# A change to a kernel

A Trainium2 kernel in Tile for eight cores. Each change is traced through the code before it is run; then its result is given, and at the end why.

## The inputs

From the reference program:

~~~python
kernel_name = 'mk_prb_d1_jaxref_r8_7e4c6c'
~~~

The reference program's inputs, by name, type and shape, before any split over the cores:

~~~text
L0_attn_hidden_states: bfloat16 [4, 1024, 128]
L0_attn_Wq: bfloat16 [1024, 128]
L0_attn_Wk: bfloat16 [1024, 128]
L0_attn_Wv: bfloat16 [1024, 128]
L0_attn_Wa: bfloat16 [16, 128]
L0_attn_ba: bfloat16 [16]
L0_attn_Wb: bfloat16 [16, 128]
L0_attn_bb: bfloat16 [16]
L0_attn_conv_q_w: bfloat16 [1024, 1, 4]
L0_attn_conv_q_b: bfloat16 [1024]
L0_attn_conv_k_w: bfloat16 [1024, 1, 4]
L0_attn_conv_k_b: bfloat16 [1024]
L0_attn_conv_v_w: bfloat16 [1024, 1, 4]
L0_attn_conv_v_b: bfloat16 [1024]
L0_attn_Wg: bfloat16 [1024, 128]
L0_attn_bg: bfloat16 [1024]
L0_attn_Wo: bfloat16 [128, 1024]
L0_ffn_gate_w: bfloat16 [128, 8]
L0_ffn_gate_b: bfloat16 [8]
L0_ffn_w1: bfloat16 [8, 128, 512]
L0_ffn_b1: bfloat16 [8, 512]
L0_ffn_w2: bfloat16 [8, 512, 128]
L0_ffn_b2: bfloat16 [8, 128]
~~~

## The kernel

This version passes the check below.

~~~python
from concourse import mybir
import concourse.bass as bass
from concourse.kernels.custom_comms.mesh import tile_mesh_allgather_device
F32 = mybir.dt.float32
BF = mybir.dt.bfloat16
ALU = mybir.AluOpType
ACTF = mybir.ActivationFunctionType
AX = mybir.AxisListType
GROUP = [list(range(8))]
NEG = -30000.0
def input_shard_spec():
    b = ("core_a", "core_b")
    spec = {"L0_attn_hidden_states": (b, None, None), "L0_attn_Wo": (None, "hbm")}
    for n in ("Wq", "Wk", "Wv", "Wa", "Wb", "Wg"):
        spec["L0_attn_" + n] = ("hbm", None)
    for n in ("conv_q_w", "conv_k_w", "conv_v_w"):
        spec["L0_attn_" + n] = ("hbm", None, None)
    for n in ("conv_q_b", "conv_k_b", "conv_v_b", "bg", "ba", "bb"):
        spec["L0_attn_" + n] = ("hbm",)
    spec["L0_ffn_w1"] = ("hbm", None, None)
    spec["L0_ffn_w2"] = ("hbm", None, None)
    spec["L0_ffn_b1"] = ("hbm", None)
    spec["L0_ffn_b2"] = ("hbm", None)
    return spec
def bc(ap, shape):
    return ap.to_broadcast(shape)
def kernel(tc, ins, outs):
    nc = tc.nc
    A = {k[8:]: v for k, v in ins.items() if k.startswith("L0_attn_")}
    M = {k[7:]: v for k, v in ins.items() if k.startswith("L0_ffn_")}
    out = outs[0]
    NT = 8
    pid = nc.vector.partition_id()
    import contextlib
    st = contextlib.ExitStack()
    with st:
        P = lambda name, bufs=1: st.enter_context(tc.sbuf_pool(name=name, bufs=bufs))
        cst = P("cst")
        per = P("per")
        wk = P("wk", 2)
        w1p = P("w1p", 1)
        dr = st.enter_context(tc.tile_pool(name="dr", bufs=1, space=bass.MemoryType.DRAM))
        ps = st.enter_context(tc.psum_pool(name="ps", bufs=1))
        NB = {"n": 3, "s": 3, "g": 2}
        def psum(shape, dt=F32, tag="g"):
            return ps.tile(shape, dt, name="ps_" + tag, tag=tag, bufs=NB[tag])
        V, S, G, T = nc.vector, nc.scalar, nc.gpsimd, nc.tensor
        x = per.tile([128, NT, 128], BF, name="x")
        nc.sync.dma_start(out=x[:], in_=A["hidden_states"][0].rearrange("(n p) d -> p n d", p=128))
        wrawt = per.tile([128, 4, 4, 128], BF, name="wrawt", tag="wraw")
        wraw = {}
        cw = {}
        for n in ("k", "v", "q"):
            cw[n] = per.tile([128, 4, 4], BF, name="cw" + n)
            (nc.scalar if n == "k" else nc.gpsimd).dma_start(out=cw[n][:], in_=A[f"conv_{n}_w"].rearrange("(t p) o k -> p t (o k)", p=128))
        for n in ("k", "v", "q", "g"):
            wraw[n] = wrawt[:, "kvqg".index(n)]
            eng = nc.sync if n in "vg" else nc.scalar
            eng.dma_start(out=wraw[n], in_=A["W" + n].rearrange("(t p) d -> p t d", p=128))
        ones = cst.tile([128, 512], BF, name="ones")
        V.memset(ones[:], 1.0)
        ident = cst.tile([128, 128], BF, name="ident")
        G.affine_select(ident[:], ones[:, 0:128], pattern=[[-1, 128]], compare_op=ALU.is_equal, fill=0.0, base=0, channel_multiplier=1)
        wab = per.tile([16, 128], BF, name="wab")
        nc.sync.dma_start(out=wab[0:8, :], in_=A["Wa"][:, :])
        nc.sync.dma_start(out=wab[8:16, :], in_=A["Wb"][:, :])
        bab = per.tile([1, 16], BF, name="bab")
        nc.sync.dma_start(out=bab[:, 0:8], in_=A["ba"][None, :])
        nc.sync.dma_start(out=bab[:, 8:16], in_=A["bb"][None, :])
        brow = per.tile([128, 2, 512], BF, name="brow")
        G.memset(brow[:], 0.0)
        nc.scalar.dma_start(out=brow[0:1, 0, :], in_=A["conv_k_b"][None, :])
        nc.scalar.dma_start(out=brow[0:1, 1, :], in_=A["conv_v_b"][None, :])
        gw = per.tile([128, 8], BF, name="gw")
        nc.sync.dma_start(out=gw[:], in_=M["gate_w"][:, :])
        gb = per.tile([1, 8], BF, name="gb")
        nc.sync.dma_start(out=gb[:], in_=M["gate_b"][None, :])
        wo = per.tile([128, 4, 128], BF, name="wo")
        nc.sync.dma_start(out=wo[:], in_=A["Wo"].rearrange("d (t c) -> d t c", c=128))
        bcol_b = per.tile([128, 2, 4], BF, name="bcol_b")
        nc.gpsimd.dma_start(out=bcol_b[:, 0, :], in_=A["conv_q_b"].rearrange("(t p) -> p t", p=128))
        nc.gpsimd.dma_start(out=bcol_b[:, 1, :], in_=A["bg"].rearrange("(t p) -> p t", p=128))
        mb1b = per.tile([128, 4, 4], BF, name="mb1b")
        nc.gpsimd.dma_start(out=mb1b[:], in_=M["b1"].rearrange("e (f p) -> p e f", p=128))
        mb2 = per.tile([4, 128], BF, name="mb2")
        nc.sync.dma_start(out=mb2[:], in_=M["b2"][:, :])
        mw = per.tile([128, 2, 2048], BF, name="mw", tag="mw")
        mw1 = mw[:, 0].rearrange("p (e f) -> p e f", e=4)
        mw2 = mw[:, 1].rearrange("p (e f d) -> p e f d", e=4, f=4)
        nc.sync.dma_start(out=mw1, in_=M["w1"].rearrange("e d f -> d e f"))
        nc.sync.dma_start(out=mw2, in_=M["w2"].rearrange("e (f p) d -> p e f d", p=128))
        blk = cst.tile([128, 128], BF, name="blk")
        G.memset(blk[:], 0.0)
        G.memset(blk[0:64, 0:64], 1.0)
        G.memset(blk[64:128, 64:128], 1.0)
        tri = cst.tile([128, 128], BF, name="tri")
        G.affine_select(tri[:], blk[:], pattern=[[1, 128]], compare_op=ALU.is_ge, fill=0.0, base=0, channel_multiplier=-1)
        strl = cst.tile([128, 128], BF, name="strl")
        G.affine_select(strl[:], blk[:], pattern=[[-1, 128]], compare_op=ALU.is_gt, fill=0.0, base=0, channel_multiplier=1)
        negm = cst.tile([128, 512], BF, name="negm")
        for i in range(4):
            G.tensor_scalar(negm[:, i * 128:(i + 1) * 128], tri[:], -NEG, NEG, ALU.mult, ALU.add)
        act = {"cls": None, "prev": [], "cur": []}
        def tab(cls, bi):
            if act["cls"] != cls:
                act["prev"], act["cur"], act["cls"] = act["cur"], [], cls
            for p in act["prev"]:
                tc.add_manual_dep(bi.ins, p.ins.name, mybir.DependencyInfo(mybir.DependencyClass.NoSync, mybir.DependencyReason.DATA), reason="act table phase")
            act["cur"].append(bi)
            return bi
        gates = {}
        def gate(key, bi):
            if key in gates:
                tc.add_manual_dep(bi.ins, gates[key].ins.name, mybir.DependencyInfo(mybir.DependencyClass.NoSync, mybir.DependencyReason.DATA), reason="order on one engine")
            return bi
        def rsqrt(dst, src, shape, nm):
            y = wk.tile(shape, F32, name="rs_y" + nm, bufs=1)
            t = wk.tile(shape, F32, name="rs_t" + nm, bufs=1)
            V.tensor_scalar(y[:].bitcast(mybir.dt.int32), src.bitcast(mybir.dt.int32), -0.5, 1597463007.0, ALU.mult, ALU.add)
            for it in range(3):
                V.tensor_tensor(t[:], y[:], y[:], ALU.mult)
                V.tensor_tensor(t[:], t[:], src, ALU.mult)
                V.tensor_scalar(t[:], t[:], -0.5, 1.5, ALU.mult, ALU.add)
                V.tensor_tensor(dst if it == 2 else y[:], y[:], t[:], ALU.mult)
        stats = wk.tile([128, NT, 6], F32, name="stats")
        mv = per.tile([128, NT, 2], F32, name="mv")
        for n in range(NT):
            V.bn_stats(stats[:, n, :], x[:, n, :])
            V.bn_aggr(mv[:, n, :], stats[:, n, :])
        rstd = per.tile([128, NT], F32, name="rstd")
        vpe = wk.tile([128, NT], F32, name="vpe")
        V.tensor_scalar(vpe[:], mv[:, :, 1], 1e-5, None, ALU.add)
        rsqrt(rstd[:], vpe[:], [128, NT], "l")
        xn = per.tile([128, NT, 128], BF, name="xn", tag="xn")
        xnT = per.tile([128, 3 + 1024], BF, name="xnT")
        V.memset(xnT[:, 0:3], 0.0)
        xT = per.tile([128, 1024], BF, name="xT", tag="xn")
        for hf in range(2):
            pt = psum([128, 4, 128], BF, "s")
            for n4 in range(4):
                n = hf * 4 + n4
                V.tensor_scalar(xn[:, n, :], x[:, n, :], mv[:, n, 0:1], rstd[:, n:n + 1], ALU.subtract, ALU.mult)
                T.transpose(pt[:, n4, :], xn[:, n, :], ident[:])
            V.tensor_copy(xnT[:, 3 + hf * 512:3 + hf * 512 + 512], pt[:].rearrange("p a b -> p (a b)"))
        wabT = per.tile([128, 16], BF, name="wabT")
        pt = psum([128, 16], BF, "g")
        T.transpose(pt[:], wab[:], ident[0:16, 0:16])
        V.tensor_copy(wabT[:], pt[:])
        pz = psum([128, NT, 16], F32, "g")
        for n in range(NT):
            T.matmul(pz[:, n, :], lhsT=xnT[:, 3 + n * 128:3 + (n + 1) * 128], rhs=wabT[:], start=(n == 0), stop=False, skip_group_check=True)
            T.matmul(pz[:, n, :], lhsT=ones[0:1, 0:128], rhs=bab[:], start=False, stop=True, skip_group_check=True)
        sp = per.tile([128, NT, 16], F32, name="sp")
        z = wk.tile([128, NT, 16], F32, name="z")
        V.tensor_scalar(z[:], pz[:], -1.0, None, ALU.mult)
        az = wk.tile([128, NT, 16], F32, name="az")
        S.activation(az[:], z[:], ACTF.Abs)
        tab("e0", S.activation(az[:], az[:], ACTF.Exp, scale=-1.0))
        tab("l0", S.activation(az[:], az[:], ACTF.Ln, bias=1.0))
        V.tensor_scalar(z[:], z[:], 0.0, None, ALU.max)
        V.tensor_tensor(sp[:], z[:], az[:], ALU.add)
        la = per.tile([128, NT, 8], BF, name="la")
        V.tensor_scalar(la[:], sp[:, :, 0:8], -1.0, None, ALU.mult)
        WTt = per.tile([128, 3, 4, 4, 128], BF, name="WTt", tag="wtt")
        WT = {}
        k_ = 0
        for n in ("k", "v", "q"):
            WT[n] = WTt[:, "kvq".index(n)]
            for ct in range(4):
                dg = wk.tile([128, 4, 128], BF, name="dg", tag="GB", bufs=4)
                V.tensor_tensor(dg[:], bc(ident[:, None, :], [128, 4, 128]), bc(cw[n][:, ct, :, None], [128, 4, 128]), ALU.mult)
                pw = psum([128, 4, 128], F32, "n")
                T.matmul(pw[:], lhsT=wraw[n][:, ct, :], rhs=dg[:], start=True, stop=True)
                if n == "v" and ct % 2:
                    V.tensor_copy(WT[n][:, :, ct, :], pw[:])
                else:
                    S.copy(WT[n][:, :, ct, :], pw[:])
                k_ += 1
        bcol = per.tile([128, 2, 4], F32, name="bcol")
        G.tensor_copy(bcol[:], bcol_b[:])
        mb1 = per.tile([128, 4, 4], F32, name="mb1")
        G.tensor_copy(mb1[:], mb1b[:])
        pg = psum([128, 2, 64], F32, "g")
        T.matmul(pg[:, 0, :], lhsT=tri[:], rhs=la[:].rearrange("p n h -> p (n h)"), start=True, stop=True)
        T.matmul(pg[:, 1, :], lhsT=strl[:], rhs=la[:].rearrange("p n h -> p (n h)"), start=True, stop=True)
        gam = per.tile([128, 2, NT, 8], F32, name="gam")
        tab("e1", S.activation(gam[:].rearrange("p a n h -> p a (n h)"), pg[:], ACTF.Exp))
        sqb = per.tile([128, NT, 8], F32, name="sqb")
        tab("e1", S.activation(sqb[:], sp[:, :, 8:16], ACTF.Exp, scale=-0.5))
        Kr = per.tile([128, NT, 512], BF, name="Kr")
        Vr = per.tile([128, NT, 512], BF, name="Vr")
        KQT = per.tile([128, 2, 4, 1024], BF, name="KQT")
        GT = per.tile([128, 4, 1024], BF, name="GT", tag="gt")
        yg = GT
        Krv = Kr[:].rearrange("p n (h d) -> p n h d", h=8)
        Vrv = Vr[:].rearrange("p n (h d) -> p n h d", h=8)
        ss = per.tile([128, NT, 8], F32, name="ss")
        rho = per.tile([128, NT, 8], F32, name="rho")
        xy = per.tile([128, 2, NT, 8], F32, name="xy")
        NH = 4
        Hbs = [per.tile([128, 4, 128], BF, name=f"Hb{i}") for i in range(NH)]
        Tec = per.tile([128, 32, 64], BF, name="Tec")
        TTec = per.tile([128, 32, 64], BF, name="TTec")
        TTe = per.tile([128, 32, 128], BF, name="TTe", tag="tte")
        Xf = [per.tile([128, 8, 128], BF, name=f"Xf{i}") for i in range(2)]
        X2f = [per.tile([128, 8, 128], BF, name=f"X2f{i}") for i in range(2)]
        TT2f = [per.tile([128, 8, 128], BF, name=f"TT2f{i}") for i in range(3)]
        AIT = per.tile([128, 32, 128], BF, name="AIT")
        PTs = [per.tile([128, 32, 128], BF, name="PT0", tag="pt0"), None]
        Es, GBs, tl, W2, cpts = {}, {}, {}, {}, {}
        def first(key, bi, done):
            if not done:
                gate(key, bi)
            return True
        def proj_kv(n, tg="n"):
            d = n < 4
            for j, w in enumerate(("k", "v")):
                pk = psum([128, 512], F32, tg)
                for k in range(4):
                    d = first("pk", T.matmul(pk[:], lhsT=xnT[:, n * 128 + k:n * 128 + k + 128], rhs=WT[w][:, k, :, :], start=(k == 0), stop=False), d)
                T.matmul(pk[:], lhsT=ones[:, 0:128], rhs=brow[:, j, :], start=False, stop=True)
                tab("s0", S.activation((Kr, Vr)[j][:, n, :], pk[:], ACTF.Silu))
                yield
        def proj_q(hf, tg="n"):
            d = hf == 0
            for ct in range(4):
                pq = psum([128, 512], F32, tg)
                for k in range(4):
                    d = first("pk", T.matmul(pq[:], lhsT=WT["q"][:, k, ct, :], rhs=xnT[:, hf * 512 + k:hf * 512 + k + 512], start=(k == 0), stop=(k == 3)), d)
                tab("s0", S.activation(KQT[:, 1, ct, hf * 512:hf * 512 + 512], pq[:], ACTF.Silu, bias=bcol[:, 0, ct:ct + 1]))
                yield
        def proj_g(tg="n"):
            d = False
            for ct in range(4):
                for hf in range(2):
                    pq = psum([128, 512], F32, tg)
                    d = first("pk", T.matmul(pq[:], lhsT=WgT[:, ct, :], rhs=xnT[:, 3 + hf * 512:3 + hf * 512 + 512], start=True, stop=True), d)
                    tab("s0", S.activation(GT[:, ct, hf * 512:hf * 512 + 512], pq[:], ACTF.Silu, bias=bcol[:, 1, ct:ct + 1]))
                    yield
        def ssq(n):
            key = "none" if n < 4 else "t0"
            ksq = wk.tile([128, 512], BF, name="ksq")
            if n < 4:
                S.activation(ksq[:], Kr[:, n], ACTF.Square)
            else:
                G.tensor_tensor(ksq[:], Kr[:, n], Kr[:, n], ALU.mult)
            gate(key, V.tensor_reduce(ss[:, n], ksq[:].rearrange("p (h d) -> p h d", h=8), AX.X, ALU.add))
            V.tensor_scalar(ss[:, n], ss[:, n], 1e-24, None, ALU.max)
            rsqrt(rho[:, n], ss[:, n], [128, 8], "k")
            V.tensor_tensor(rho[:, n], rho[:, n], sqb[:, n], ALU.mult)
            scale(V, Krv[:, n], Krv[:, n], rho[:, n])
            yield
        def scale(eng, dst, src, sc):
            return eng.tensor_tensor(dst, src, bc(sc[:, :, None], [128, 8, 64]), ALU.mult)
        def sumsq(which, n, sq):
            pq = psum([128, 8, 64], F32, "gs"[1 - which])
            for h in range(8):
                T.matmul(pq[:, h, :], lhsT=Es[n][:, h, :], rhs=sq[:, h, :], start=(h == 0), stop=True, skip_group_check=True)
            V.tensor_reduce(xy[:, which, n, :], pq[:], AX.X, ALU.max)
        def prepE(n, cls):
            le = wk.tile([128, 8, 128], BF, name="le", bufs=2)
            gates[f"le{n}"] = (V if n in (1, 3) else G).tensor_tensor(le[:], bc(tri[:, None, :], [128, 8, 128]), bc(la[:, n, :, None], [128, 8, 128]), ALU.mult)
            if n < 6:
                E = wk.tile([128, 8, 128], BF, name="E", bufs=5)
            else:
                E = wtb[:, 32 + (n - 6) * 8:40 + (n - 6) * 8, :]
            Es[n] = E
            for i in range(2):
                pe = psum([128, 512], F32, "g")
                T.matmul(pe[:], lhsT=strl[:], rhs=le[:, i * 4:i * 4 + 4, :], start=True, stop=False)
                T.matmul(pe[:], lhsT=ident[:], rhs=negm[:], start=False, stop=True)
                tab(cls, S.activation(E[:, i * 4:i * 4 + 4, :].rearrange("p a b -> p (a b)"), pe[:], ACTF.Exp))
            yield
            lx = wk.tile([128, 8, 64], BF, name="lx", bufs=1)
            gates[f"lx{n}"] = G.tensor_copy(lx[:], bc(la[:, n, :, None], [128, 8, 64]))
            pb = psum([128, 4, 128], F32, "g")
            for hp in range(4):
                T.matmul(pb[:, hp, :], lhsT=lx[:, 2 * hp:2 * hp + 2, :].rearrange("p r d -> p (r d)"), rhs=tri[:], start=True, stop=True)
            GBs[n] = wk.tile([128, 4, 128], BF, name="GB", tag="GB", bufs=4)
            tab(cls, S.activation(GBs[n][:], pb[:], ACTF.Exp))
            yield
        def prepK(n, tg):
            t0 = n * 128
            g0 = (n % 4) * 8
            E, PT = Es[n], PTs[n // 4]
            pt = psum([128, 4, 128], BF, tg)
            for hp in range(4):
                T.transpose(pt[:, hp, :], Kr[:, n, hp * 128:hp * 128 + 128], ident[:])
            S.copy(KQT[:, 0, :, t0:t0 + 128], pt[:])
            yield
            for j, dst in enumerate((AIT, PT)):
                for par in range(2):
                    rows = slice(par * 64, par * 64 + 64)
                    pm = psum([128, 4, 128], F32, tg)
                    for hp in range(4):
                        gates["pk" if n < 4 else "pk1"] = T.matmul(pm[:, hp, :], lhsT=KQT[rows, 0, hp, t0:t0 + 128], rhs=KQT[rows, j, hp, t0:t0 + 128], start=True, stop=True)
                    V.tensor_tensor(dst[:, g0 + par:g0 + 8:2, :], pm[:], E[:, par:8:2, :], ALU.mult)
                    yield
                if j == 0:
                    if n % 4 == 0:
                        cpts[n // 4] = wk.tile([128, 32, 32], BF, name="cpt", tag="cT", bufs=1)
                    for q in range(4):
                        r = slice(q * 32, q * 32 + 32)
                        V.tensor_copy(cpts[n // 4][r, g0:g0 + 8, :], AIT[r, g0:g0 + 8, q * 32:q * 32 + 32])
                    G.affine_select(AIT[:, g0:g0 + 8, :], AIT[:, g0:g0 + 8, :], pattern=[[0, 8], [-1, 128]], compare_op=ALU.not_equal, fill=1.0, base=0, channel_multiplier=1)
        def prepL(n):
            t0 = n * 128
            ksq = wk.tile([128, 8, 64], BF, name="ksq")
            gate(("t0", "t1")[n // 4], V.tensor_tensor(ksq[:], Krv[:, n], Krv[:, n], ALU.mult))
            sumsq(1, n, ksq)
            yield
            KG = wk.tile([128, 8, 64], BF, name="KG", bufs=4)
            Kt = wk.tile([128, 8, 64], BF, name="Kt", bufs=4)
            tl[n] = (KG, Kt)
            scale(G, KG[:], Krv[:, n], gam[:, 0, n])
            gate(("t0", "t1")[n // 4], scale(V, Vrv[:, n], Vrv[:, n], sqb[:, n]))
            scale(G, Kt[:], Krv[:, n], gam[:, 1, n])
            gate(("t0", "t1")[n // 4], V.tensor_tensor(KQT[:, 0, :, t0:t0 + 128], KQT[:, 1, :, t0:t0 + 128], GBs[n][:], ALU.mult))
            yield
        def t16(b):
            cpt = cpts[b]
            Ad = wk.tile([128, 33, 32], BF, name="Ad", tag="AT", bufs=1)
            V.transpose(Ad[:, 0:32, :], cpt[:].rearrange("p g t -> p t g"))
            yield
            Td = wk.tile([128, 33, 32], BF, name="Td", bufs=1)
            Tf = Td[:].rearrange("p a b -> p (a b)")
            G.memset(Td[:], 0.0)
            G.memset(Tf[:, 0:1024:33], 1.0)
            def diag16(t):
                return t[:].rearrange("p a b -> p (a b)").rearrange("p (b x) -> p b x", b=2)[:, :, 0:512].rearrange("p b (t s) -> p b t s", s=32)
            Tv, Av = diag16(Td), diag16(Ad)
            for r in range(15):
                m, w = 15 - r, r + 1
                tmp = wk.tile([128, 2, 15, 16], BF, name="tmp", bufs=2)
                V.tensor_tensor(tmp[:, :, 0:m, 0:w], bc(Av[:, :, r + 1:16, r:r + 1], [128, 2, m, w]), bc(Tv[:, :, r:r + 1, 0:w], [128, 2, m, w]), ALU.mult)
                V.tensor_tensor(Tv[:, :, r + 1:16, 0:w], Tv[:, :, r + 1:16, 0:w], tmp[:, :, 0:m, 0:w], ALU.subtract)
                if r % 2:
                    yield
            Tc = wk.tile([128, 32, 32], BF, name="Tc", tag="cT", bufs=1)
            TTc = wk.tile([128, 32, 32], BF, name="TTc", tag="AT", bufs=1)
            V.transpose(TTc[:].rearrange("p g t -> p t g"), Td[:, 0:32, :])
            V.transpose(Tc[:].rearrange("p g s -> p s g"), Td[:, 0:32, :].rearrange("p t s -> p s t"))
            for q in range(4):
                r = slice(q * 32, q * 32 + 32)
                cc_ = (q % 2) * 32
                gates[f"t{b}"] = V.tensor_copy(Tec[r, :, cc_:cc_ + 32], Tc[r, :, :])
                (S.copy if q % 2 else G.tensor_copy)(TTe[r, :, q * 32:q * 32 + 32], TTc[r, :, :])
            for q in range(4):
                r = slice(q * 32, q * 32 + 32)
                cc_ = (q % 2) * 32
                (S.copy if q % 2 else G.tensor_copy)(TTec[r, :, cc_:cc_ + 32], TTc[r, :, :])
            yield
        def newton(n):
            g0 = (n % 4) * 8
            Xc = wk.tile([128, 8, 64], BF, name="Xc", bufs=2)
            T1 = wk.tile([128, 8, 64], BF, name="T1c", bufs=2)
            TT1 = wk.tile([128, 8, 64], BF, name="TT1c", bufs=2)
            X, X2, TT2 = Xf[n % 2], X2f[n % 2], TT2f[n % 3]
            def mm(lhs, rhs):
                pp = psum([128, 8, 64], F32, "n")
                for g in range(8):
                    T.matmul(pp[:, g, :], lhsT=lhs[:, g, :], rhs=rhs[:, g, :], start=True, stop=True)
                return pp
            i2 = bc(ident2[:, None, :], [128, 8, 64])
            a, tec, ttec, tte = AIT[:, g0:g0 + 8], Tec[:, g0:g0 + 8], TTec[:, g0:g0 + 8], TTe[:, g0:g0 + 8]
            lo, hi = slice(0, 64), slice(64, 128)
            pp = mm(a, tec)
            V.tensor_tensor(Xc[:], i2, pp[:], ALU.subtract)
            yield
            for q in (lo, hi):
                G.tensor_copy(X[q, :, q], Xc[q])
            pp = mm(tte, Xc)
            S.copy(T1[:], pp[:])
            yield
            pp = mm(a, T1)
            for q in (lo, hi):
                V.tensor_tensor(X2[q, :, q], bc(ident2[q, None, :], [64, 8, 64]), pp[q], ALU.subtract)
            pp = mm(X, ttec)
            S.copy(TT1[:], pp[:])
            yield
            pp = mm(X2, TT1)
            for q in (lo, hi):
                S.copy(TT2[q, :, q], pp[q])
            yield
            pw = psum([128, 4, 128], F32, "n")
            KG = tl[n][0]
            for par in range(2):
                for hp in range(4):
                    T.matmul(pw[par * 64:par * 64 + 64, hp, :], lhsT=KG[:, 2 * hp + par, :], rhs=TT2[:, 2 * hp + par, :], start=(hp == 0), stop=True, skip_group_check=True)
            WKT = wk.tile([128, 4, 128], BF, name="WKT", bufs=4)
            S.activation(WKT[:], pw[:], ACTF.Copy, scale=-1.0)
            W2[n] = (WKT, TT2)
            yield
        def pair(ap):
            return ap.rearrange("p (h r) d -> p h (r d)", r=2)
        def scan(n):
            WKT, TT2 = W2[n]
            Kt, GB, PT = tl[n][1], GBs[n], PTs[n // 4]
            g0 = (n % 4) * 8
            t0 = n * 128
            U = wk.tile([128, 8, 64], BF, name="U", bufs=2)
            pu = psum([128, 8, 64], F32, "s")
            for h in range(8):
                T.matmul(pu[:, h, :], lhsT=TT2[:, h, :], rhs=Vrv[:, n, h, :], start=(h == 0), stop=False, skip_group_check=True)
            po = None
            first = True
            for cp in range(2):
                c = 2 * n + cp
                H0, H1 = Hbs[c % NH], Hbs[(c + 1) % NH]
                rows = slice(cp * 64, cp * 64 + 64)
                if c < 15:
                    dgm = wk.tile([128, 4, 128], BF, name="dgm", bufs=3)
                    gate("lx3", G.tensor_tensor(dgm[:], bc(ident[:, None, :], [128, 4, 128]), bc(GB[:, :, cp * 64 + 63:cp * 64 + 64], [128, 4, 128]), ALU.mult))
                for hp in range(4):
                    T.matmul(pair(pu[rows])[:, hp, :], lhsT=WKT[:, hp, cp * 64:cp * 64 + 64], rhs=H0[:, hp, :], start=False, stop=True, skip_group_check=True)
                V.tensor_copy(U[rows, 0:4, :], pu[rows, 0:4, :])
                S.copy(U[rows, 4:8, :], pu[rows, 4:8, :])
                yield
                if c < 15:
                    ph = psum([128, 4, 128], F32, "s")
                    for hp in range(4):
                        T.matmul(ph[:, hp, :], lhsT=dgm[:, hp, :], rhs=H0[:, hp, :], start=(hp == 0), stop=False, skip_group_check=True)
                    for hp in range(4):
                        T.matmul(ph[:, hp, :], lhsT=pair(Kt[rows])[:, hp], rhs=pair(U[rows])[:, hp], start=False, stop=True, skip_group_check=True)
                    V.tensor_copy(H1[0:64, :, 0:64], ph[0:64, :, 0:64])
                    S.copy(H1[64:128, :, 64:128], ph[64:128, :, 64:128])
                if po is None:
                    po = psum([128, 4, 128], F32, "s")
                for hp in range(4):
                    T.matmul(po[:, hp, cp * 64:cp * 64 + 64], lhsT=H0[:, hp, :], rhs=KQT[:, 0, hp, t0 + cp * 64:t0 + cp * 64 + 64], start=first, stop=False, skip_group_check=True)
                    first = False
                yield
            usq = wk.tile([128, 8, 64], BF, name="usq", bufs=1)
            S.activation(usq[:], pu[:], ACTF.Square)
            for hp in range(4):
                for par in range(2):
                    T.matmul(po[par * 64:par * 64 + 64, hp, :], lhsT=U[:, 2 * hp + par, :], rhs=PT[:, g0 + 2 * hp + par, :], start=False, stop=True, skip_group_check=True)
            V.tensor_tensor(yg[:, :, t0:t0 + 128], po[:], GT[:, :, t0:t0 + 128], ALU.mult)
            sumsq(0, n, usq)
            yield
        def sequential():
            for ct in range(4):
                for hf in range(2):
                    pq = psum([128, 512], F32, "g")
                    T.matmul(pq[:], lhsT=WgT[:, ct, :], rhs=xnT[:, 3 + hf * 512:3 + hf * 512 + 512], start=True, stop=True)
                    S.activation(GT[:, ct, hf * 512:hf * 512 + 512], pq[:], ACTF.Silu, bias=bcol[:, 1, ct:ct + 1])
            qd = dr.tile([1024, 512], BF, name="qd")
            kd = dr.tile([1024, 512], BF, name="kd")
            ad = dr.tile([1024, 8], F32, name="ad")
            aa = wk.tile([128, NT, 8], F32, name="aa", tag="sxy", bufs=1)
            S.activation(aa[:], sp[:, :, 0:8], ACTF.Exp, scale=-1.0)
            nc.sync.dma_start(out=ad[:, :].rearrange("(n p) h -> p n h", p=128), in_=aa[:])
            VT = KQT[:, 0]
            for n in range(NT):
                pt = psum([128, 4, 128], BF, "g")
                for hp in range(4):
                    T.transpose(pt[:, hp, :], KQT[:, 1, hp, n * 128:n * 128 + 128], ident[:])
                qs = wk.tile([128, 512], BF, name="qs", tag="ksq")
                V.tensor_copy(qs[:], pt[:].rearrange("p a b -> p (a b)"))
                nc.sync.dma_start(out=qd[n * 128:n * 128 + 128, :], in_=qs[:])
                nc.sync.dma_start(out=kd[n * 128:n * 128 + 128, :], in_=Kr[:, n, :])
                pt = psum([128, 4, 128], BF, "g")
                for hp in range(4):
                    T.transpose(pt[:, hp, :], Vr[:, n, hp * 128:hp * 128 + 128], ident[:])
                V.tensor_copy(VT[:, :, n * 128:n * 128 + 128], pt[:])
            f1 = wk.tile([128, 2, 4, 64], F32, name="f1", tag="T1", bufs=1)
            st_, w = f1[:, 0], f1[:, 1]
            V.memset(f1[:], 0.0)
            with tc.For_i(0, 1024, 1) as t:
                kq = wk.tile([128, 2, 4, 64], BF, name="kq", tag="ksq")
                ab = wk.tile([128, 4], F32, name="ab", tag="ab", bufs=1)
                uu = wk.tile([128, 3, 4], F32, name="uu", tag="uu", bufs=1)
                for par in range(2):
                    r = slice(par * 64, par * 64 + 64)
                    for j, d in enumerate((kd, qd)):
                        nc.sync.dma_start(out=kq[r, j], in_=bc(d[bass.ds(t, 1), :].rearrange("o (h r d) -> o r h d", r=2, d=64)[:, par], [64, 4, 64]))
                    nc.sync.dma_start(out=ab[r, :], in_=bc(ad[bass.ds(t, 1), :].rearrange("o (h r) -> o r h", r=2)[:, par], [64, 4]))
                V.tensor_tensor(w, st_, kq[:, 0], ALU.mult)
                V.tensor_reduce(uu[:, 0], w, AX.X, ALU.add)
                V.tensor_tensor(uu[:, 0], uu[:, 0], ab[:], ALU.mult)
                V.tensor_tensor(uu[:, 1], VT[:, :, bass.ds(t, 1)].rearrange("p h o -> p (h o)"), uu[:, 0], ALU.subtract)
                V.tensor_tensor(st_, st_, bc(ab[:, :, None], [128, 4, 64]), ALU.mult)
                V.tensor_tensor(w, kq[:, 0], bc(uu[:, 1, :, None], [128, 4, 64]), ALU.mult)
                V.tensor_tensor(st_, st_, w, ALU.add)
                V.tensor_scalar(st_, st_, -5.0, 5.0, ALU.max, ALU.min)
                V.tensor_tensor(w, st_, kq[:, 1], ALU.mult)
                V.tensor_reduce(uu[:, 2], w, AX.X, ALU.add)
                V.tensor_tensor(yg[:, :, bass.ds(t, 1)], uu[:, 2, :, None], GT[:, :, bass.ds(t, 1)], ALU.mult)
        def drive(*gs):
            gs = [g if isinstance(g, tuple) else (g, 1) for g in gs]
            while gs:
                keep_ = []
                for g, k in gs:
                    alive = True
                    for _ in range(k):
                        if next(g, g) is g:
                            alive = False
                            break
                    if alive:
                        keep_.append((g, k))
                gs = keep_
        def chain(*gs):
            for g in gs:
                yield from (g() if callable(g) else g)
        def both(n):
            gs = [newton(n), prepL(n)]
            while gs:
                gs = [g for g in gs if next(g, g) is not g]
                yield
        def call(f, *a):
            f(*a)
            yield
        drive(chain(*[prepE(n, "e1") for n in range(4)]))
        ident2 = cst.tile([128, 64], F32, name="ident2")
        for q in (0, 64):
            G.tensor_scalar(ident2[q:q + 64, :], ident[q:q + 64, q:q + 64], 2.0, None, ALU.mult)
        utri = cst.tile([128, 128], BF, name="utri")
        G.affine_select(utri[:], ones[:, 0:128], pattern=[[1, 128]], compare_op=ALU.is_ge, fill=0.0, base=0, channel_multiplier=-1)
        srow = cst.tile([128, 2, 128], F32, name="srow")
        for i in range(2):
            G.affine_select(srow[:, i, :], ones[:, 0:128], pattern=[[0, 128]], compare_op=ALU.is_equal, fill=0.0, base=-(i * 64 + 63), channel_multiplier=1)
        ctab = cst.tile([128, 8, 10], F32, name="ctab")
        G.memset(ctab[:], 0.0)
        for b in range(1, 4):
            for r in range(0, 2 * b, 2):
                G.memset(ctab[:, 2 * b:2 * b + 2, r:r + 1], 1.0)
        for p in range(8):
            G.memset(ctab[:, p:p + 1, 8 + p % 2:9 + p % 2], 1.0)
        for i in range(NH):
            G.memset(Hbs[i][:], 0.0)
        for tz in [TTe, Tec, TTec] + Xf + X2f + TT2f:
            gate("lx3", G.memset(tz[:].bitcast(F32), 0.0))
        kv = [proj_kv(n) for n in range(4)]
        WgT = per.tile([128, 4, 128], BF, name="WgT")
        WoT = per.tile([128, 4, 128], BF, name="WoT")
        pt = psum([128, 8, 128], BF, "s")
        for ct in range(4):
            T.transpose(pt[:, ct, :], wraw["g"][:, ct, :], ident[:])
            T.transpose(pt[:, 4 + ct, :], wo[:, ct, :], ident[:])
        V.tensor_copy(WgT[:], pt[:, 0:4, :])
        V.tensor_copy(WoT[:], pt[:, 4:8, :])
        csel = cst.tile([128, 10], F32, name="csel")
        V.tensor_copy(csel[:], ctab[:, bass.ds(pid, 1), :].rearrange("p a b -> p (a b)"))
        for hf in range(2):
            pt = psum([128, 4, 128], BF, "s")
            for n4 in range(4):
                T.transpose(pt[:, n4, :], x[:, hf * 4 + n4, :], ident[:])
            gates["xT"] = V.tensor_copy(xT[:, hf * 512:hf * 512 + 512], pt[:].rearrange("p a b -> p (a b)"))
        wl = per.tile([128, NT, 4], F32, name="wl")
        wlT = per.tile([4, NT, 128], BF, name="wlT")
        acc = per.tile([128, NT, 128], F32, name="acc", tag="wraw")
        gate("le3", V.tensor_scalar(acc[:], x[:], 0.5, None, ALU.mult))
        def moe(hf, e, tg="n"):
            hT = wk.tile([128, 4, 512], BF, name="hT", bufs=1)
            for f in range(4):
                pf = psum([128, 512], F32, tg)
                T.matmul(pf[:], lhsT=mw1[:, e, f * 128:(f + 1) * 128], rhs=xnT[:, 3 + hf * 512:3 + hf * 512 + 512], start=True, stop=True)
                S.activation(hT[:, f, :], pf[:], ACTF.Relu, bias=mb1[:, e, f:f + 1])
                if f == 1:
                    yield
            yield
            po = psum([128, 4, 128], F32, tg)
            for t4 in range(4):
                for f in range(4):
                    T.matmul(po[:, t4, :], lhsT=hT[:, f, t4 * 128:(t4 + 1) * 128], rhs=mw2[:, e, f, :], start=(f == 0 and t4 == 0), stop=(f == 3), skip_group_check=True)
            for t4 in range(4):
                n = hf * 4 + t4
                V.scalar_tensor_tensor(acc[:, n, :], po[:, t4, :], wl[:, n, e:e + 1], acc[:, n, :], ALU.mult, ALU.add)
            yield
        def outproj(dst, n0, nn):
            po = psum([128, 4, 128], F32, "g")
            first = True
            for t4 in range(nn):
                n = n0 + t4
                T.matmul(po[:, t4, :], lhsT=wlT[:, n, :], rhs=mb2[:], start=first, stop=False, skip_group_check=True)
                first = False
                for hp in range(4):
                    T.matmul(po[:, t4, :], lhsT=yg[:, hp, n * 128:(n + 1) * 128], rhs=WoT[:, hp, :], start=False, stop=(hp == 3), skip_group_check=True)
            V.tensor_tensor(dst, po[:, 0:nn, :], acc[:, n0:n0 + nn, :], ALU.add)
        def exchange(part, every):
            tile_mesh_allgather_device(tc, every[:], part[:].rearrange("p n d -> p (n d)"), "R p f -> S p R f", replica_groups=GROUP)
        def finish(every, n0, nn):
            ev = every[:].rearrange("p (b h) (n d) -> p b h n d", h=2, d=128)
            for b in range(0, 4, 2):
                V.tensor_tensor(res[:, b:b + 2, n0:n0 + nn], ev[:, b:b + 2, 0], ev[:, b:b + 2, 1], ALU.add)
                for b_ in (b, b + 1):
                    (nc.sync, nc.scalar)[b_ % 2].dma_start(out=out[b_, n0 * 128:(n0 + nn) * 128].rearrange("(n p) d -> p n d", p=128), in_=res[:, b_, n0:n0 + nn])
        def routing():
            plg = psum([128, NT, 8], F32, "s")
            for n in range(NT):
                T.matmul(plg[:, n, :], lhsT=xT[:, n * 128:(n + 1) * 128], rhs=gw[:], start=(n == 0), stop=True, skip_group_check=True)
            pcs = psum([128, 2, 8], F32, "s")
            T.matmul(pcs[:, 0, :], lhsT=ones[:, 0:128], rhs=gw[:], start=True, stop=True, skip_group_check=True)
            T.matmul(pcs[:, 1, :], lhsT=ones[0:1, 0:128], rhs=gb[:], start=False, stop=True, skip_group_check=True)
            csb = wk.tile([128, 2, 8], F32, name="csb")
            gate("le3", V.tensor_copy(csb[:], pcs[:]))
            lg = per.tile([128, NT, 8], F32, name="lg")
            t8 = wk.tile([128, NT, 8], F32, name="t8")
            gate("le3", V.tensor_tensor(t8[:], bc(mv[:, :, 0:1], [128, NT, 8]), bc(csb[:, 0:1, :], [128, NT, 8]), ALU.mult))
            V.tensor_tensor(lg[:], plg[:], t8[:], ALU.subtract)
            V.tensor_tensor(lg[:], lg[:], bc(rstd[:, :, None], [128, NT, 8]), ALU.mult)
            V.tensor_tensor(lg[:], lg[:], bc(csb[:, 1:2, :], [128, NT, 8]), ALU.add)
            mx = per.tile([128, NT, 8], F32, name="mx")
            for n in range(NT):
                V.max(mx[:, n, :], lg[:, n, :])
            sel = per.tile([128, NT, 8], BF, name="sel")
            V.tensor_tensor(sel[:], lg[:], bc(mx[:, :, 1:2], [128, NT, 8]), ALU.is_ge)
            pr = psum([128, NT + 1, 8], F32, "s")
            T.matmul(pr[:, 0:NT, :], lhsT=utri[:], rhs=sel[:], start=True, stop=False, skip_group_check=True)
            for m in range(NT):
                T.matmul(pr[:, m + 1:NT + 1, :], lhsT=ones[:, 0:128], rhs=bc(sel[:, m:m + 1, :], [128, NT - m, 8]), start=False, stop=(m == NT - 1), skip_group_check=True)
            rk = per.tile([128, NT + 1, 8], F32, name="rk")
            V.tensor_copy(rk[:], pr[:])
            cnt = per.tile([128, 8], F32, name="cnt")
            V.tensor_copy(cnt[:], rk[:, NT, :])
            call = per.tile([128, 8, 8], F32, name="call")
            tile_mesh_allgather_device(tc, call[:], cnt[:], "R p f -> S p R f", replica_groups=GROUP)
            pre = wk.tile([128, 8, 8], F32, name="pre")
            V.tensor_tensor(pre[:], call[:], bc(csel[:, 0:8, None], [128, 8, 8]), ALU.mult)
            pfx = wk.tile([128, 8], F32, name="pfx")
            V.tensor_reduce(pfx[:], pre[:].rearrange("p r e -> p e r"), AX.X, ALU.add)
            V.tensor_tensor(rk[:, 0:NT, :], rk[:, 0:NT, :], bc(pfx[:, None, :], [128, NT, 8]), ALU.add)
            keep = wk.tile([128, NT, 8], F32, name="keep")
            V.tensor_scalar(keep[:], rk[:, 0:NT, :], 640.0, None, ALU.is_le)
            V.tensor_tensor(keep[:], keep[:], sel[:], ALU.mult)
            ex = wk.tile([128, NT, 8], F32, name="ex")
            V.tensor_tensor(ex[:], lg[:], bc(mx[:, :, 0:1], [128, NT, 8]), ALU.subtract)
            tab("e1", S.activation(ex[:], ex[:], ACTF.Exp))
            den = wk.tile([128, NT], F32, name="den")
            V.tensor_tensor(den[:], mx[:, :, 1], mx[:, :, 0], ALU.subtract)
            tab("e1", S.activation(den[:], den[:], ACTF.Exp))
            V.tensor_scalar(den[:], den[:], 1.0, None, ALU.add)
            V.reciprocal(den[:], den[:])
            V.tensor_tensor(ex[:], ex[:], keep[:], ALU.mult)
            V.tensor_tensor(ex[:], ex[:], bc(den[:, :, None], [128, NT, 8]), ALU.mult)
            wl2 = wk.tile([128, NT, 4], F32, name="wl2")
            V.tensor_scalar(wl[:], ex[:, :, 0:4], csel[:, 8:9], None, ALU.mult)
            V.tensor_scalar(wl2[:], ex[:, :, 4:8], csel[:, 9:10], None, ALU.mult)
            V.tensor_tensor(wl[:], wl[:], wl2[:], ALU.add)
            wlb = per.tile([128, NT, 4], BF, name="wlb")
            V.tensor_copy(wlb[:], wl[:])
            pt = psum([4, NT, 128], BF, "s")
            for n in range(NT):
                T.transpose(pt[:, n, :], wlb[:, n, :], ident[:])
            V.tensor_copy(wlT[:], pt[:])
            yield
        drive(routing())
        drive(chain(kv[0], ssq(0), kv[1], proj_q(0), ssq(1), kv[2], prepK(0, "g"), ssq(2), kv[3], prepK(1, "g"), ssq(3), prepK(2, "g"), prepK(3, "g")))
        drive(t16(0))
        drive(chain(*[proj_kv(n, "s") for n in range(4, 8)], proj_q(1, "s"), proj_g("s")))
        drive(chain(moe(0, 0, "s"), moe(0, 1, "s")))
        wtb = per.tile([128, 48, 128], BF, name="wtb", tag="wtt")
        PTs[1] = wtb[:, 0:32, :]
        drive(both(0))
        drive(chain(*[(lambda n=n: scan(n)) for n in range(4)]),
              (chain(*[both(n) for n in range(1, 4)],
                     *[g for n in range(4, 8) for g in (prepE(n, "e2"), ssq(n), prepK(n, "g"))], t16(1)), 4))
        drive(chain(moe(0, 2), moe(0, 3), *[moe(1, e) for e in range(4)]))
        drive(both(4))
        part0 = per.tile([128, 4, 128], BF, name="part0")
        part1 = per.tile([128, 3, 128], BF, name="part1")
        part2 = per.tile([128, 1, 128], BF, name="part2")
        ev0 = per.tile([128, 8, 512], BF, name="ev0", tag="pt0")
        evx = per.tile([128, 4096], BF, name="evx", tag="tte")
        ev1 = evx[:, 0:3072].rearrange("p (r f) -> p r f", r=8)
        ev2 = evx[:, 3072:4096].rearrange("p (r f) -> p r f", r=8)
        def send(part, ev, n0, nn):
            outproj(part[:], n0, nn)
            exchange(part, ev)
        def recv(ev, n0, nn):
            finish(ev, n0, nn)
        def early():
            send(part0, ev0, 0, 4)
            yield
        drive(chain(*[(lambda n=n: scan(n)) for n in range(4, 7)]),
              (chain(*[both(n) for n in range(5, 8)]), 2),
              chain(early()))
        res = per.tile([128, 4, NT, 128], BF, name="res", tag="mw")
        drive((lambda: scan(7))(), call(send, part1, ev1, 4, 3), call(recv, ev0, 0, 4))
        send(part2, ev2, 7, 1)
        recv(ev1, 4, 3)
        recv(ev2, 7, 1)
        pse = psum([128, 2, 128], F32, "g")
        pga = psum([128, 2, 64], F32, "g")
        for i in range(2):
            T.matmul(pga[:, i, :], lhsT=srow[:, i, :], rhs=gam[:, 0].rearrange("p n h -> p (n h)"), start=(i == 0), stop=True, skip_group_check=True)
            T.matmul(pse[:, i, :], lhsT=srow[:, i, :], rhs=xy[:].rearrange("p a n h -> p (a n h)"), start=(i == 0), stop=True, skip_group_check=True)
        gend = wk.tile([128, 2, 8, 17], F32, name="gend", bufs=1)
        xend = wk.tile([128, 2, 8, 17], F32, name="xend", bufs=1)
        car = wk.tile([128, 2, 8, 17], F32, name="car", bufs=1)
        V.memset(gend[:, :, :, 0:1], 0.0)
        V.memset(xend[:, :, :, 0:1], 0.0)
        for i in range(2):
            for a in range(2):
                V.tensor_copy(gend[:, a, :, 1 + i:17:2], pga[:, i, :].rearrange("p (n h) -> p h n", h=8))
                V.tensor_copy(xend[:, a, :, 1 + i:17:2], pse[:, i, a * 64:a * 64 + 64].rearrange("p (n h) -> p h n", h=8))
        V.tensor_tensor_scan(car[:].rearrange("p a h c -> p (a h c)"), gend[:].rearrange("p a h c -> p (a h c)"), xend[:].rearrange("p a h c -> p (a h c)"), 0.0, ALU.mult, ALU.add)
        sxy = wk.tile([128, 2, NT, 8], F32, name="sxy", bufs=1)
        for i in range(2):
            r = slice(i * 64, i * 64 + 64)
            for a in range(2):
                V.tensor_tensor(sxy[r, a], car[r, a, :, i:16:2].rearrange("p h n -> p n h"), gam[r, 0], ALU.mult)
        V.tensor_tensor(sxy[:], sxy[:], xy[:], ALU.add)
        okt = wk.tile([128, NT * 8], F32, name="okt", bufs=1)
        V.tensor_tensor(okt[:], sxy[:, 0].rearrange("p n h -> p (n h)"), sxy[:, 1].rearrange("p n h -> p (n h)"), ALU.mult)
        V.tensor_scalar(okt[:], okt[:], 4.95 * 4.95, None, ALU.is_le)
        okm = per.tile([128, 8], BF, name="okm", bufs=1)
        V.tensor_reduce(okm[:], okt[:].rearrange("p (n h) -> p h n", h=8), AX.X, ALU.min)
        okall = per.tile([128, 8, 8], BF, name="okall")
        tile_mesh_allgather_device(tc, okall[:], okm[:], "R p f -> S p R f", replica_groups=GROUP)
        okc = wk.tile([1, 1], F32, name="okc", bufs=1)
        pok = psum([1, 64], F32, "g")
        T.matmul(pok[:], lhsT=ones[:, 0:1], rhs=okall[:].rearrange("p a b -> p (a b)"), start=True, stop=True)
        V.tensor_reduce(okc[:], pok[:], AX.X, ALU.add)
        oki = wk.tile([1, 1], mybir.dt.int32, name="oki", bufs=1)
        V.tensor_copy(oki[:], okc[:])
        nok = nc.values_load(oki[0:1, 0:1], min_val=0, max_val=8192)
        with tc.If(nok < 8192):
            sequential()
            for a_ in ((part0, ev0, 0, 4), (part1, ev1, 4, 3), (part2, ev2, 7, 1)):
                send(*a_)
                recv(*a_[1:])
~~~

## The check

Each version is built for the chip and then run in the instruction-level simulator with its race detector on. The run must end, and the outputs must be finite and agree with the reference within bounds. A version can fail by a data race, a semaphore race, a deadlock, NaN or inf, wrong values, a read of memory that it has not written, or a refusal by the build. The simulator fills memory that was never written with NaN and refuses most reads of bytes that still belong to an earlier tile. Tile gives a tile its slot at its first write; tiles of one tag take their slots in the order in which the code first writes them, while other ready work may be reordered; a deadlock over slots is found when the kernel is built.

## Change 1, to the kernel above

~~~diff
--- before.py
+++ after.py
@@ -163,11 +163,10 @@
         V.tensor_scalar(la[:], sp[:, :, 0:8], -1.0, None, ALU.mult)
         WTt = per.tile([128, 3, 4, 4, 128], BF, name="WTt", tag="wtt")
         WT = {}
-        k_ = 0
-        for n in ("k", "v", "q"):
+        def wprep(n):
             WT[n] = WTt[:, "kvq".index(n)]
             for ct in range(4):
-                dg = wk.tile([128, 4, 128], BF, name="dg", tag="GB", bufs=4)
+                dg = wk.tile([128, 4, 128], BF, name="dg", tag="KG", bufs=4)
                 V.tensor_tensor(dg[:], bc(ident[:, None, :], [128, 4, 128]), bc(cw[n][:, ct, :, None], [128, 4, 128]), ALU.mult)
                 pw = psum([128, 4, 128], F32, "n")
                 T.matmul(pw[:], lhsT=wraw[n][:, ct, :], rhs=dg[:], start=True, stop=True)
@@ -175,7 +174,8 @@
                     V.tensor_copy(WT[n][:, :, ct, :], pw[:])
                 else:
                     S.copy(WT[n][:, :, ct, :], pw[:])
-                k_ += 1
+        wprep("k")
+        wprep("v")
         bcol = per.tile([128, 2, 4], F32, name="bcol")
         G.tensor_copy(bcol[:], bcol_b[:])
         mb1 = per.tile([128, 4, 4], F32, name="mb1")
@@ -238,7 +238,7 @@
                     tab("s0", S.activation(GT[:, ct, hf * 512:hf * 512 + 512], pq[:], ACTF.Silu, bias=bcol[:, 1, ct:ct + 1]))
                     yield
         def ssq(n):
-            key = "none" if n < 4 else "t0"
+            key = "none" if n < 4 else "x0"
             ksq = wk.tile([128, 512], BF, name="ksq")
             if n < 4:
                 S.activation(ksq[:], Kr[:, n], ACTF.Square)
@@ -306,16 +306,16 @@
         def prepL(n):
             t0 = n * 128
             ksq = wk.tile([128, 8, 64], BF, name="ksq")
-            gate(("t0", "t1")[n // 4], V.tensor_tensor(ksq[:], Krv[:, n], Krv[:, n], ALU.mult))
+            gate(("t0", "x0", "x0", "x0", "t1", "x4", "x4", "x4")[n], V.tensor_tensor(ksq[:], Krv[:, n], Krv[:, n], ALU.mult))
             sumsq(1, n, ksq)
             yield
-            KG = wk.tile([128, 8, 64], BF, name="KG", bufs=4)
+            KG = wk.tile([128, 8, 64], BF, name="KG", tag="KG", bufs=4)
             Kt = wk.tile([128, 8, 64], BF, name="Kt", bufs=4)
             tl[n] = (KG, Kt)
             scale(G, KG[:], Krv[:, n], gam[:, 0, n])
-            gate(("t0", "t1")[n // 4], scale(V, Vrv[:, n], Vrv[:, n], sqb[:, n]))
+            gate(("t0", "x0", "x0", "x0", "t1", "x4", "x4", "x4")[n], scale(V, Vrv[:, n], Vrv[:, n], sqb[:, n]))
             scale(G, Kt[:], Krv[:, n], gam[:, 1, n])
-            gate(("t0", "t1")[n // 4], V.tensor_tensor(KQT[:, 0, :, t0:t0 + 128], KQT[:, 1, :, t0:t0 + 128], GBs[n][:], ALU.mult))
+            gate(("t0", "x0", "x0", "x0", "t1", "x4", "x4", "x4")[n], V.tensor_tensor(KQT[:, 0, :, t0:t0 + 128], KQT[:, 1, :, t0:t0 + 128], GBs[n][:], ALU.mult))
             yield
         def t16(b):
             cpt = cpts[b]
@@ -338,17 +338,15 @@
                     yield
             Tc = wk.tile([128, 32, 32], BF, name="Tc", tag="cT", bufs=1)
             TTc = wk.tile([128, 32, 32], BF, name="TTc", tag="AT", bufs=1)
+            V.transpose(Tc[:].rearrange("p g s -> p s g"), Td[:, 0:32, :].rearrange("p t s -> p s t"))
             V.transpose(TTc[:].rearrange("p g t -> p t g"), Td[:, 0:32, :])
-            V.transpose(Tc[:].rearrange("p g s -> p s g"), Td[:, 0:32, :].rearrange("p t s -> p s t"))
-            for q in range(4):
-                r = slice(q * 32, q * 32 + 32)
-                cc_ = (q % 2) * 32
-                gates[f"t{b}"] = V.tensor_copy(Tec[r, :, cc_:cc_ + 32], Tc[r, :, :])
-                (S.copy if q % 2 else G.tensor_copy)(TTe[r, :, q * 32:q * 32 + 32], TTc[r, :, :])
-            for q in range(4):
-                r = slice(q * 32, q * 32 + 32)
-                cc_ = (q % 2) * 32
-                (S.copy if q % 2 else G.tensor_copy)(TTec[r, :, cc_:cc_ + 32], TTc[r, :, :])
+            qs = [(slice(q * 32, q * 32 + 32), q * 32, (q % 2) * 32) for q in range(4)]
+            for r, c0, c1 in qs:
+                V.tensor_copy(Tec[r, :, c1:c1 + 32], Tc[r, :, :])
+            for r, c0, c1 in qs:
+                gates[f"t{b}"] = V.tensor_copy(TTe[r, :, c0:c0 + 32], TTc[r, :, :])
+            for r, c0, c1 in qs:
+                (S.copy if c1 else G.tensor_copy)(TTec[r, :, c1:c1 + 32], TTc[r, :, :])
             yield
         def newton(n):
             g0 = (n % 4) * 8
@@ -374,7 +372,7 @@
             yield
             pp = mm(a, T1)
             for q in (lo, hi):
-                V.tensor_tensor(X2[q, :, q], bc(ident2[q, None, :], [64, 8, 64]), pp[q], ALU.subtract)
+                gates[f"x{n}"] = V.tensor_tensor(X2[q, :, q], bc(ident2[q, None, :], [64, 8, 64]), pp[q], ALU.subtract)
             pp = mm(X, ttec)
             S.copy(TT1[:], pp[:])
             yield
@@ -499,6 +497,13 @@
                     if alive:
                         keep_.append((g, k))
                 gs = keep_
+        def pri(off, g):
+            g = g() if callable(g) else g
+            while True:
+                with tc.high_priority(off):
+                    if next(g, g) is g:
+                        return
+                yield
         def chain(*gs):
             for g in gs:
                 yield from (g() if callable(g) else g)
@@ -511,6 +516,7 @@
             f(*a)
             yield
         drive(chain(*[prepE(n, "e1") for n in range(4)]))
+        wprep("q")
         ident2 = cst.tile([128, 64], F32, name="ident2")
         for q in (0, 64):
             G.tensor_scalar(ident2[q:q + 64, :], ident[q:q + 64, q:q + 64], 2.0, None, ALU.mult)
@@ -644,19 +650,19 @@
                 T.transpose(pt[:, n, :], wlb[:, n, :], ident[:])
             V.tensor_copy(wlT[:], pt[:])
             yield
-        drive(routing())
+        drive(pri(-1500, routing()))
         drive(chain(kv[0], ssq(0), kv[1], proj_q(0), ssq(1), kv[2], prepK(0, "g"), ssq(2), kv[3], prepK(1, "g"), ssq(3), prepK(2, "g"), prepK(3, "g")))
-        drive(t16(0))
-        drive(chain(*[proj_kv(n, "s") for n in range(4, 8)], proj_q(1, "s"), proj_g("s")))
-        drive(chain(moe(0, 0, "s"), moe(0, 1, "s")))
+        drive(pri(1000, t16(0)))
+        drive(pri(-1200, chain(*[proj_kv(n, "s") for n in range(4, 8)], proj_q(1, "s"), proj_g("s"))))
+        drive(pri(-3000, chain(moe(0, 0, "s"), moe(0, 1, "s"))))
         wtb = per.tile([128, 48, 128], BF, name="wtb", tag="wtt")
         PTs[1] = wtb[:, 0:32, :]
-        drive(both(0))
+        drive(pri(1000, both(0)))
         drive(chain(*[(lambda n=n: scan(n)) for n in range(4)]),
               (chain(*[both(n) for n in range(1, 4)],
-                     *[g for n in range(4, 8) for g in (prepE(n, "e2"), ssq(n), prepK(n, "g"))], t16(1)), 4))
-        drive(chain(moe(0, 2), moe(0, 3), *[moe(1, e) for e in range(4)]))
-        drive(both(4))
+                     *[g for n in range(4, 8) for g in (prepE(n, "e2"), ssq(n), prepK(n, "g"))], pri(1000, t16(1))), 4))
+        drive(pri(-1000, chain(moe(0, 2), moe(0, 3), *[moe(1, e) for e in range(4)])))
+        drive(pri(1000, both(4)))
         part0 = per.tile([128, 4, 128], BF, name="part0")
         part1 = per.tile([128, 3, 128], BF, name="part1")
         part2 = per.tile([128, 1, 128], BF, name="part2")
~~~

### Trace

1. The hunks in order.
 - The weight loop becomes `wprep(n)`. `dg` moves from tag `"GB"` to tag `"KG"` (4 slots), and `k_` goes. Only `wprep("k")` and `wprep("v")` are called there.
 - `ssq(n)` for n ≥ 4 is gated on `"x0"` instead of `"t0"`.
 - `prepL` gates become t0, x0, x0, x0, t1, x4, x4, x4, and `KG` gets the explicit tag `"KG"`.
 - `t16`: the two transposes swap. All `TTe` copies go to the vector engine, `gates["t{b}"]` becomes the last `TTe` copy, and the `TTec` copies stay split between S and G.
 - `newton` records `gates["x{n}"]` at the `X2` write.
 - `pri` is added, using `tc.high_priority(off)`.
 - `wprep("q")` is called after the first four `prepE`.
 - `routing`, `t16`, the late projections, `moe` and `both(0)`, `both(4)` are wrapped in `pri`.

2. Does `WT["q"]` exist before its reader? The reader is `proj_q`, `lhsT=WT["q"][:, k, ct, :]`. Its body runs only inside `drive(chain(kv[0], ssq(0), ...` far below `wprep("q")`. The generators in `kv` read `"k"` and `"v"` and are lazy as well. Inside `wprep`, `WT`, `wraw`, `cw` and `WTt` are closure names already bound. The write of all four `ct` columns precedes the read in code, so Tile orders it. `k_` had no other reader. Closed.

3. Does the later read of `wraw["q"]` meet `acc`, which takes slot `"wraw"`? The order in code is `wprep("q")` matmuls, then the transposes of `wraw["g"]`, then `acc = per.tile(... tag="wraw")` and its `tensor_scalar`. The last reader is before the new tile's first write, so the release is waited for. That write is gated on `le3`, a vector instruction (n = 3 picks V), and `le3` depends only on `tri`, `la` and a slot of `le`. No path leads from `acc` back to `wprep("q")`. Closed.

4. Tag `"KG"`: 4 slots of 4·128·2 = 1024 bytes for `dg`, and 8·64·2 = 1024 for `KG`. First writes in code order are dg 1-4 (k), 5-8 (v), 9-12 (q), then KG(0) to KG(7). dg 5 needs dg 1 released by its matmul, and that matmul needs `wraw` and a slot of PSUM tag `"n"`. KG(0) needs dg 9 released, read by one matmul of `wprep("q")`. KG(3) takes the last slot. KG(4) needs KG(0), read in `newton(0)` at the `pw` matmuls, traced before `both(4)`. Tag `"GB"` now serves only GBs(0) to GBs(7). GBs(4) waits for the readers of GBs(0) in `prepL(0)` and `scan(0)`, neither of which needs GBs(4). No space is added. Closed.

5. PSUM tag `"n"` with 3 slots: 8 `pw` tiles, then 4 for q, then `kv[0]` and onward. `prepE` uses tag `"g"` and does not interleave. Each `pw` is drained by one copy. The copies to S carry no `tab` edge, so no class edge holds them. Closed.

6. Do the gate keys exist when looked up? `gate` adds an edge only under `if key in gates`, so an absent key would lose an order but break no data.
 - `t0` is set by `t16(0)`, before `both(0)`.
 - `x0` is set by `newton(0)` in `both(0)`, before `both(1)` and `ssq(4)`.
 - `t1` is set in `t16(1)`, whose chain is exhausted before `both(4)`.
 - `x4` is set in `both(4)`, before `both(5)`.

 All edges point backwards in the trace. Each joins two V instructions, which suits a NoSync edge: `X2` is written by `V.tensor_tensor`, and the gated `ssq` instruction is `V.tensor_reduce`.

7. Can an x0 edge close a cycle with slot order? `X2(0)` needs `a`, `T1`, `Xc`, `tec`, `tte`, PSUM tag `"n"` and `ident2`. What waits on x0 takes `ksq` (2 slots) and PSUM `"g"` through `sumsq(1, n, ksq)`. Code order for `ksq` is prepL(0), prepL(1), prepL(2), prepL(3), and ssq(4) onward; for `"g"` it is prepK(3), prepL(0), prepL(1), then prepE(4). `newton(0)` takes neither tag, and prepL(0) waits on t0 only. For x4, `newton(4)` needs tag `"n"` behind `moe(0,2)` to `moe(1,3)`; those need `hT`, `wl`, `acc` and `xnT`, none of them gated on x4. `X2f[0]` was last read by `newton(2)`. No cycle.

8. `t16`: `Tc` shares tag `"cT"` (1 slot) with `cpt`, and `TTc` shares `"AT"` (1 slot) with `Ad`. `cpt`'s only reader is the transpose into `Ad`. `Ad`'s last reader is the loop trip r = 14, the last of `range(15)`. `Tc` now goes first, `TTc` second; they are in different tags, so neither order within a tag moves. Both transposes only read `Td`, which is not overwritten until `t16(1)`. `cpts[1]`, written in `prepK(4)`, needs `Tc(0)` released by four `Tec` copies, traced earlier. `Ad(1)` needs `TTc(0)` released by the `TTe` and `TTec` copies, also earlier.

9. Does the copy rewrite keep the same values? `qs` gives (0-32, 0, 0), (32-64, 32, 32), (64-96, 64, 0), (96-128, 96, 32). `TTe` columns q·32 and `Tec` columns (q%2)·32 are as before. `S.copy if c1` is true for q odd, as before. Each V copy has one bf16 SBUF input with source and destination on the same partitions. The hang of two Vector instructions, by the Trainium skill's VectorE page, needs an instruction with two SBUF tensor inputs in different quadrants, which a copy is not. The G memset of `TTe` precedes, and Tile orders it.

10. `t16(1)` overwrites `TTe` and `Tec`, which `newton(3)` reads. In the chain `both(3)` is exhausted before `t16(1)` is traced, so these are tracked write-after-read edges; raised priority moves only ready work.

11. `pri`: `callable` of a generator is false, so `g` stays. Each `next` runs inside the context, and the `yield` is outside it, so no priority leaks into another generator. The return on exhaustion matches `chain`. Wrapping `t16(1)` keeps its number of yields, so `W2[n]` and `tl[n]` are still filled before the matching `scan(n)` looks them up. What `tc.high_priority` does with a negative offset is not printed.

12. Can the lowered priorities starve a slot? `moe(0,0,"s")` at -3000 holds places in tag `"s"` (3 slots) ahead of `scan(0)`'s `pu`. `scan(0)` waits, while `moe` needs only `wl`, `acc` and `hT`. `wl` comes from `routing` at -1500, whose exponentials are class e1 and wait only on class l0. The s0 class waits on e1, and e2 waits on s0, which includes the projections at -1200. `wtb` takes slot `"wtt"` after the last projection reads `WTt`, and those projections wait on `gates["pk"]`, an earlier matmul. Every one of these edges points backwards, so by them alone low-priority work runs late but runs.

13. Weighing: arithmetic is unchanged, no tile grows, and no synchronisation is hand-written. The riskiest new access is the late read of `wraw["q"]` against `acc` in one slot, closed by `acc` being allocated and written after `wprep("q")`. Next is the KG slot sharing, closed by the one-matmul life of each `dg`. What remains open is the scheduler's reaction to the new priorities and edges; if it failed, a deadlock over slots would be the likely form. The forecast is a pass.

Verdict before the run: it passes the check (chance of passing: 83 in 100).

### Result

The version passed the check.

## Why change 1 passed

A near version deadlocked:

~~~text
concourse.bass_interp.DeadlockException: Deadlock detected!
Tile Td_1999 (needed by I-2000, InstMemset from kernel.py::327) is waiting for a slot of tag 'Td' (without tag= or offset=, a tile's tag is its name) of pool 'wk' (bufs=1); all of that tag's slots are held by Td_907.
Tile acc_503 (needed by I-504, InstTensorScalarPtr from kernel.py::558) is waiting for a slot of tag 'wraw' of pool 'per' (bufs=1); all of that tag's slots are held by wrawt_115.
Tile dg_416 (needed by I-417, InstTensorTensor from kernel.py::170) is waiting for a slot of tag 'GB' of pool 'wk' (bufs=4); all of that tag's slots are held by GB_354, GB_374, GB_394, GB_414.
[cut]
~~~

From that version to this one:

~~~diff
--- before.py
+++ after.py
@@ -167,5 +167,5 @@
             WT[n] = WTt[:, "kvq".index(n)]
             for ct in range(4):
-                dg = wk.tile([128, 4, 128], BF, name="dg", tag="GB", bufs=4)
+                dg = wk.tile([128, 4, 128], BF, name="dg", tag="KG", bufs=4)
                 V.tensor_tensor(dg[:], bc(ident[:, None, :], [128, 4, 128]), bc(cw[n][:, ct, :, None], [128, 4, 128]), ALU.mult)
                 pw = psum([128, 4, 128], F32, "n")
@@ -310,5 +310,5 @@
             sumsq(1, n, ksq)
             yield
-            KG = wk.tile([128, 8, 64], BF, name="KG", bufs=4)
+            KG = wk.tile([128, 8, 64], BF, name="KG", tag="KG", bufs=4)
             Kt = wk.tile([128, 8, 64], BF, name="Kt", bufs=4)
             tl[n] = (KG, Kt)
~~~

Most fragile place: `wprep("q")` now runs after `prepE` has been traced for n = 0 to 3. In the near version its `dg` still had `tag="GB"`, `bufs=4`. Those four slots already held GBs(0) to GBs(3), read only in `prepL` and `scan`. `prepL(0)` multiplies `KQT[:, 1, ...]` by `GBs[n]`; `proj_q` writes that from `WT["q"]`, which needs `dg`. So `dg` waited on tiles whose readers in `prepL` need `dg`.

The message names it: `dg_416` waits for `'GB'`, held by `GB_354, GB_374, GB_394, GB_414`. `acc_503` waits for `'wraw'` because the q matmuls still have to read `wrawt_115`. `Td_1999` behind `Td_907` is likely a consequence too.

With `tag="KG"` on both `dg` and `KG`, all twelve `dg` are first written before KG(0), and each is released by one matmul. KG(0) to KG(3) then take the slots of dg 9 to 12, and nothing that produces `dg` reads `KG`. The earlier passing kernel kept `"GB"` safely because its q loop stood before `prepE`.

The rule comes from the message and the stated slot behaviour: when all slots of a tile's tag are held, the tile waits until a holder has had its last use. The build finds this, so the near version yields no program.

On a chip. No chip run of this version is shown, and a pass in the simulator leaves that open.

The trace in hindsight. The forecast was right. Step 4 decided it: it orders all twelve `dg` before KG(0) and leaves `"GB"` to GBs alone. Step 7 is false in "`prepK(3), prepL(0), prepL(1), then prepE(4)`": prepL(2) and prepL(3) also take `"g"` before prepE(4), since `both` runs for n = 1 to 3 first; its conclusion stands. Step 13 closes the sharing "by the one-matmul life of each `dg`", which held in the deadlocked version too; what differs is who holds the slots before `dg`. Step 2 is false where it says that the body of `proj_q` runs only inside `drive(chain(kv[0], ssq(0), ...`: `proj_q(1, "s")` runs in the later `drive(pri(-1200, ...))`, which also stands after `wprep("q")`, so its conclusion stands. Step 12 is false where it says that `moe` needs only `wl`, `acc` and `hT`: it also reads `xnT`, `mw1`, `mw2` and `mb1`, all written earlier in the code, so nothing changes. Steps 11 and 12 rest on `tc.high_priority`, whose code is not printed. The pass settles the doubt in step 13 about slots under the new priorities for this build only.

To carry over. When a producer is moved later past tiles that share its slot tag and hold all of that tag's slots, check whether the readers that free those slots depend on that producer's result; if they do, one cure is a tag whose earlier holders are freed without it.
